# A change to a kernel

A Trainium2 kernel in raw Bass. Each change is traced through the code before it is run; then its result is given, and at the end why.

## The inputs

From the reference program:

~~~python
kernel_name = 'mk_prb_d1_jaxref_r4_5b9f2b'
~~~

The reference program's inputs, by name, type and shape:

~~~text
L0_attn_hidden_states: float32 [2, 4096, 256]
L0_attn_Wq: float32 [256, 256]
L0_attn_bq: float32 [256]
L0_attn_Wk: float32 [256, 256]
L0_attn_bk: float32 [256]
L0_attn_Wv: float32 [256, 256]
L0_attn_bv: float32 [256]
L0_attn_Wo: float32 [256, 256]
L0_attn_bo: float32 [256]
L0_ffn_Wg: float32 [8, 256, 256]
L0_ffn_Wu: float32 [8, 256, 256]
L0_ffn_Wd: float32 [8, 256, 256]
L0_ffn_Wr: float32 [256, 8]
L0_ffn_temperature: float32 [1]
~~~

## The kernel

This version passes the check below. Parts that the changes do not touch are left out, as marked.

~~~python
import concourse.bass as bass
from concourse import mybir
from contextlib import ExitStack
F32 = mybir.dt.float32
BF16 = mybir.dt.bfloat16
F32R = mybir.dt.float32r
ALU = mybir.AluOpType
ACT = mybir.ActivationFunctionType
AX = mybir.AxisListType
P = 128
B, S, D = 2, 4096, 256
H, HD = 16, 16
E, FI = 8, 256
TOK = B * S
KC = D // P
GT = 512
NG = TOK // GT
GPB = S // GT
TPG = GT // P
NT = TOK // P
HEADS = B * H
KB = S // P
QH = S // 2
QSUB = QH // GT
QT = QH // P
BANKS = S // GT
RINGB = 4
MAXIMA = 3 * BANKS // RINGB
AHEAD = 4
SUPERS = 2 * B * H
TERMS = 3 * HD
ROWSM = TERMS + 2
VC = 32
PRING = 16
STB = 3
SLOTS = KB * QSUB
DIVIDE_AT = 14
RING = 2
HELD = 4
ORDER = ((0, 1, 0), (0, 0, 1))
FIRST = 4
SCALE = HD ** -0.5
EPS = 1e-5
CENTER, LOWER, UPPER = 0.36787944117144233, 0.5 - 0.28768207245178085, 0.5
TINY = 1e-8
DMA = 16
def tools(nc, ctx):
    def sb(name, shape, dt):
        return ctx.enter_context(nc.sbuf_tensor(name, shape, dt))
    def pb(name, shape, dt):
        return ctx.enter_context(nc.psum_tensor(name, shape, dt))
    def sem(name):
        return ctx.enter_context(nc.semaphore(name))
# ... lines 54 to 61 left out
        last = nc.tensor.matmul(out, lhs[k][a], rhs[k][b], start=(n == 0), stop=(n == len(terms) - 1))
# ... lines 63 to 71 left out
        w, half = ((0, 0), (1, 0), (1, 1), (0, 1))[part_n]
        for grp in range(2):
            for term in range(3):
                head_rows(nc, c, w, 0, 0, grp, term, half * QH, QH).then_inc(c.first_in[part_n], DMA)
def setup_phase(nc, a, c):
    with ExitStack() as ctx:
        sb, pb, sem = tools(nc, ctx)
        wnat = sb("wnat", [P, 4, KC, D], F32)
        raw = [sb(f"raw{n}", [P, E, KC, FI], F32) for n in range(3)]
        wr = sb("wr", [P, KC, E], F32)
        bq, temp = sb("bq", [P, KC], F32), sb("temp", [P, 1], F32)
        psT = [pb(f"psT{i}", [P, 512], F32) for i in range(2)]
        s_w = sem("w_loaded")
        s_raw = [sem(f"experts_loaded{n}") for n in range(3)]
        s_zero = sem("zeroed")
        s_id = sem("identity_ready")
        s_const = sem("constants_ready")
        s_t = sem("weight_transposed")
        s_high = sem("high_ready")
        s_low = sem("low_ready")
        s_ehigh = sem("expert_high_ready")
        s_small = sem("small_loaded")
        ones = sb("ones", [P, 2 * S // P], F32)
        s_ones = sem("ones_set")
        s_stored = sem("ones_stored")
        block = ctx.enter_context(nc.Block())
        @block.sync
        def _(sp):
            for n, name in enumerate(("Wq", "Wk", "Wv", "Wo")):
                sp.dma_start(wnat[:, n, :, :], a[name].rearrange("(c p) i -> p c i", p=P)).then_inc(s_w, DMA)
            sp.dma_start(bq[:, :], a["bq"].rearrange("(c p) -> p c", p=P), allow_slow_non_contiguous=True).then_inc(s_small, DMA)
            sp.dma_start(c.bk[:, :], a["bk"].rearrange("(c p) -> p c", p=P), allow_slow_non_contiguous=True).then_inc(s_small, DMA)
            sp.dma_start(c.bv[:, :], a["bv"].partition_broadcast(P)).then_inc(s_small, DMA)
            sp.dma_start(c.bo[:, :], a["bo"].partition_broadcast(P)).then_inc(s_small, DMA)
            sp.dma_start(temp[:, :], a["temperature"].partition_broadcast(P)).then_inc(s_small, DMA)
            sp.dma_start(wr[:, :, :], a["Wr"].rearrange("(c p) e -> p c e", p=P)).then_inc(s_small, DMA)
            for n, name in enumerate(("Wg", "Wu", "Wd")):
                sp.dma_start(raw[n][:, :, :, :], a[name].rearrange("e (c p) i -> p e c i", p=P)).then_inc(s_raw[n], DMA)
            sp.wait_ge(s_ones, 1)
            sp.dma_start(c.ones_d.rearrange("r (x f) -> (r x) f", x=P // 2), ones[:, :]).then_inc(s_stored, DMA)
            sp.wait_ge(s_stored, DMA)
        @block.gpsimd
        def _(pool):
            nc.gpsimd.memset(c.ident[:, :], 0.0).then_inc(s_zero, 1)
            nc.gpsimd.memset(c.before[:, :, :], 1.0).then_inc(s_zero, 1)
            nc.gpsimd.memset(ones[:, :], 1.0).then_inc(s_ones, 1)
            pool.wait_ge(s_zero, 2)
            nc.gpsimd.affine_select(out=c.ident[:, :], in_=c.ident[:, :], compare_op=ALU.not_equal, fill=1.0,
                                    base=0, pattern=[[-1, P]], channel_multiplier=1).then_inc(s_id, 1)
            nc.gpsimd.affine_select(out=c.before[:, :, :], in_=c.before[:, :, :], compare_op=ALU.is_gt, fill=0.0,
                                    base=0, pattern=[[1, E], [-1, E]], channel_multiplier=0).then_inc(s_id, 1)
            pool.wait_ge(s_ehigh, 3 * 2)
            nc.gpsimd.tensor_tensor(c.experts[1][:, 2, E - 2:, :, :], raw[2][:, E - 2:, :, :], c.experts[0][:, 2, E - 2:, :, :], ALU.subtract).then_inc(s_id, 1)
        @block.tensor
        def _(pe):
            pe.wait_ge(s_id, 1)
            pe.wait_ge(s_w, 4 * DMA)
            for n in range(4):
                for i in range(KC):
                    u = KC * n + i
                    if u >= 2:
                        pe.wait_ge(s_low, u - 1)
                    for o in range(KC):
                        last = nc.tensor.transpose(psT[u % 2][:, o * P:(o + 1) * P], wnat[:, n, o, i * P:(i + 1) * P], c.ident[:, :])
                    last.then_inc(s_t, 1)
        @block.scalar
        def _(act):
            for u in range(4 * KC):
                act.wait_ge(s_t, u + 1)
                nc.scalar.activation(c.wT[u // KC][0][:, u % KC, :], psT[u % 2][:, 0:D], ACT.Identity,
                                     scale=SCALE if u < KC else 1.0).then_inc(s_high, 1)
            for n in range(3):
                act.wait_ge(s_raw[n], DMA)
                for e0 in (0, E // 2):
                    nc.scalar.activation(c.experts[0][:, n, e0:e0 + E // 2, :, :], raw[n][:, e0:e0 + E // 2, :, :], ACT.Identity).then_inc(s_ehigh, 1)
        @block.vector
        def _(dve):
            for n in range(4):
                for i in range(KC):
                    u = KC * n + i
                    dve.wait_ge(s_high, u + 1)
                    nc.vector.scalar_tensor_tensor(out=c.wT[n][1][:, i, :], in0=psT[u % 2][:, 0:D], scalar=SCALE if n == 0 else 1.0,
                                                   in1=c.wT[n][0][:, i, :].bitcast(F32), op0=ALU.mult, op1=ALU.subtract).then_inc(s_low, 1)
            dve.wait_ge(s_id, 1)
            nc.vector.memset(c.eps[:, :], EPS).then_inc(s_const, 1)
            dve.wait_ge(s_small, 6 * DMA)
            nc.vector.tensor_scalar(c.bqs[:, :], bq[:, :], SCALE, None, ALU.mult).then_inc(s_const, 1)
            nc.vector.reciprocal(c.rtemp[:, :], temp[:, :]).then_inc(s_const, 1)
            nc.vector.tensor_copy(c.wr[0][:, :, :], wr[:, :, :]).then_inc(s_const, 1)
            dve.wait_ge(s_const, 4)
            nc.vector.tensor_tensor(c.wr[1][:, :, :], wr[:, :, :], c.wr[0][:, :, :], ALU.subtract).then_inc(s_const, 1)
            for n in range(3):
                for half, e0 in enumerate((0, E // 2)):
                    e1 = E - 2 if n == 2 and e0 else e0 + E // 2
                    dve.wait_ge(s_ehigh, 2 * n + half + 1)
                    nc.vector.tensor_tensor(c.experts[1][:, n, e0:e1, :, :], raw[n][:, e0:e1, :, :], c.experts[0][:, n, e0:e1, :, :],
                                            ALU.subtract).then_inc(s_const, 1)
MISC = (("x", 0), ("x", 1), ("route", 0), ("q", 0), ("q", 1), ("k", 0), ("k", 1), ("v", 0), ("v", 1))
MISC_AFTER = {1: (0, 1), 2: (2,), 3: (3, 4), 5: (5, 6), 7: (7, 8)}
SPLITS = 2 * KC
LINKS = 25
def token_phase(nc, a, c):
    with ExitStack() as ctx:
        sb, pb, sem = tools(nc, ctx)
        x_in = [sb(f"x_in{i}", [P, TPG, D], F32) for i in range(2)]
        base = [sb(f"base{i}", [P, TPG, D], F32) for i in range(2)]
# ... lines 178 to 180 left out
        gated = [sb(f"gated{i}", [P, GT], F32) for i in range(2)]
        hraw = [sb(f"hraw{i}", [P, GT], F32) for i in range(2)]
        hid = [[sb(f"hid{i}{hl}", [P, KC, GT], F32R) for hl in range(2)] for i in range(2)]
        v_sb = [sb(f"v_sb{i}", [P, 2, D], F32) for i in range(2)]
        stats = sb("stats", [P, TPG, 6], F32)
        mv = sb("mv", [P, TPG, 2], F32)
        std = sb("std", [P, TPG], F32)
        rstd = sb("rstd", [P, TPG], F32)
# ... lines 189 to 195 left out
        down = [pb(f"down{i}", [P, 2, D], F32) for i in range(2)]
# ... lines 197 to 215 left out
        base_init = sem("base_init")
        base_stored = [sem(f"base_stored{i}") for i in range(2)]
        last_base_stored = sem("last_base_stored")
        vchain = sem("vector_chain")
        passed = sem("passed")
        block = ctx.enter_context(nc.Block())
        def rolled(engine, before, body):
            before()
            with engine.Fori(0, NG // 2 - 1) as gg:
                body(2 * gg, 0, False, True)
                body(2 * gg + 1, 1, False, True)
            body(NG - 2, 0, False, False)
            body(NG - 1, 1, True, False)
# ... lines 229 to 231 left out
        def _(sp):
            def load(g, par):
                sp.dma_start(x_in[par][:, :, :], tokens_of(a["x"], g)).then_inc(x_loaded[par], DMA)
            def store_parts(g):
                for u in range(SPLITS):
                    w, half = divmod(u, KC)
                    wait_alone(sp, misc_free, g * len(MISC) + KC + 1 + u + 1, passed)
                    sp.dma_start(c.parts_d[w, :, bass.ds((g // GPB) * D + half * P, P), bass.ds((g % GPB) * GT, GT)].rearrange("r p t -> p r t"),
                                 part[u % 2][:, :, :].bitcast(F32)).then_inc(parts_stored[u % 2], DMA)
            def store_v(g):
                for i in range(2):
                    wait_alone(sp, misc_free, g * len(MISC) + len(MISC) - 1 + i, passed)
                    sp.dma_start(c.v_d[bass.ds(g * GT + 2 * i * P, 2 * P), :].rearrange("(t p) d -> p t d", p=P),
                                 v_sb[i][:, :, :]).then_inc(v_stored[i], DMA)
            def before():
                for i in range(2):
                    sp.sem_inc(base_stored[i], DMA)
                    sp.sem_inc(parts_stored[i], DMA)
                    sp.sem_inc(v_stored[i], DMA)
                load(0, 0)
                load(1, 1)
                store_parts(0)
                store_v(0)
            def body(g, par, last, more):
                if more:
                    sp.wait_ge(xn_done, g + 1)
                    wait_alone(sp, base_init, g + 1, passed)
                    load(g + 2, par)
                if not last:
                    store_parts(g + 1)
                    store_v(g + 1)
                if last:
                    for i in range(2):
                        sp.wait_ge(parts_stored[i], (SPLITS // 2 * NG + 1) * DMA)
                    sp.wait_ge(gu_full, NG * E * KC)
                    first_head(nc, c, (0, 1))
                else:
                    wait_alone(sp, down_used, (g + 1) * E * 2 + 2, passed)
                    sp.dma_start(tokens_of(c.base_d, g), base[par][:, :, :]).then_inc(base_stored[par], DMA)
            rolled(sp, before, body)
            sp.wait_ge(last_base_stored, DMA)
            for i in range(2):
                sp.wait_ge(base_stored[i], (NG // 2 + 1 - i) * DMA)
                sp.wait_ge(parts_stored[i], (SPLITS // 2 * NG + 1) * DMA)
                sp.wait_ge(v_stored[i], (NG + 1) * DMA)
        def pieces(pair, c0=0, cols=None):
            return [[v[:, k, c0:c0 + cols if cols else None] for v in pair] for k in range(KC)]
        def tile_of(pair, t):
            return pieces(pair, t * P, P)
        @block.tensor
        def _(pe):
            def misc_unit(g, par, n, first):
                kind, i = MISC[n]
                if n >= 2 or not first:
                    pe.wait_ge(misc_free, g * len(MISC) + n - 1)
                bank = misc[(par * len(MISC) + n) % 2]
                if kind == "x":
                    pe.wait_ge(xn_done, g + 1)
                    for t in range(TPG):
                        last = nc.tensor.transpose(bank[:, t * P:(t + 1) * P], xn[:, t, i * P:(i + 1) * P], c.ident[:, :])
                elif kind == "route":
                    pe.wait_ge(misc_free, g * len(MISC) + KC)
                    for t in range(TPG):
                        last = product(nc, bank[:, t * E:(t + 1) * E], tile_of(xT[par], t), pieces(c.wr), low_low=True)
                elif kind in "qk":
                    last = product(nc, bank[:, :], pieces(c.wT["qk".index(kind)], i * P, P), pieces(xT[par]))
                else:
                    for j in range(2):
                        last = product(nc, bank[:, j * D:(j + 1) * D], tile_of(xT[par], 2 * i + j), pieces(c.wT[2]))
                last.then_inc(misc_full, 1)
            def expert(w, e, c0, cols):
                return [[v[:, w, e, k, c0:c0 + cols] for v in c.experts] for k in range(KC)]
            def gate_up(g, par, e):
                for half in range(KC):
                    pe.wait_ge(hid_ready, (g * E + e) * KC + half + 1)
                    for w, bank in ((0, gate[half]), (1, up[half])):
                        last = product(nc, bank[:, :], expert(w, e, half * P, P), pieces(xT[par]))
                    last.then_inc(gu_full, 1)
            def down_proj(g, e):
                idx = g * E + e
                pe.wait_ge(hl_ready, idx * KC + KC + 2)
                for hf in range(2):
                    pe.wait_ge(down_used, idx * 2 + hf + 1)
                    for j in range(2):
                        t = 2 * hf + j
                        last = product(nc, down[hf][:, j, :], tile_of(hid[e % 2], t), expert(2, e, 0, D))
                    last.then_inc(down_full, 1)
            def before():
                for n in range(len(MISC)):
                    misc_unit(0, 0, n, True)
            def body(g, par, last, more):
                for e in range(E):
                    gate_up(g, par, e)
                    if e:
                        down_proj(g, e - 1)
                    if not last:
                        for n in MISC_AFTER.get(e, ()):
                            misc_unit(g + 1, 1 - par, n, False)
                down_proj(g, E - 1)
            rolled(pe, before, body)
        @block.scalar
        def _(act):
            def root(g):
                act.wait_ge(stats_done, g + 1)
                nc.scalar.activation(std[:, :], mv[:, :, 1], ACT.Sqrt, bias=c.eps[:, 0:1]).then_inc(std_done, 1)
            def misc_unit(g, par, n):
                kind, i = MISC[n]
                if kind == "route":
                    act.wait_ge(misc_free, g * len(MISC) + n + 1)
                    nc.scalar.activation(rt[:, 1, :, :], rt[:, 0, :, :], ACT.Exp, scale=-1.0).then_inc(exp_given, 1)
                    act.wait_ge(dist_ready, g + 1)
                    nc.scalar.activation(rt[:, 6, :, :], rt[:, 5, :, :], ACT.Exp, scale=-1.0 / 0.1).then_inc(exp_given, 1)
                    nc.scalar.activation(rt[:, 7, :, :], rt[:, 5, :, :], ACT.Exp, scale=-1.0 / 0.3).then_inc(exp_given, 1)
                    return
                if kind == "v":
                    return
                act.wait_ge(misc_full, g * len(MISC) + n + 1)
                bank = misc[(par * len(MISC) + n) % 2]
                if kind == "x":
                    nc.scalar.activation(xT[par][0][:, i, :], bank[:, :], ACT.Identity).then_inc(xh_ready, 1)
                    return
                u = (0 if kind == "q" else KC) + i
                bias = c.bqs if kind == "q" else c.bk
                act.wait_ge(parts_stored[u % 2], (g * (SPLITS // 2) + u // 2 + 1) * DMA)
                nc.scalar.activation(part[u % 2][:, 0, :], bank[:, :], ACT.Identity, bias=bias[:, i:i + 1]).then_inc(high_given, 1)
            def before():
                root(0)
                for n in range(len(MISC)):
                    misc_unit(0, 0, n)
            def body(g, par, last, more):
                for e in range(E):
                    for half in range(KC):
                        act.wait_ge(gu_full, (g * E + e) * KC + half + 1)
                        nc.scalar.activation(gated[half][:, :], gate[half][:, :], ACT.Silu).then_inc(silu_done, 1)
                    for half in range(KC):
                        act.wait_ge(hid_ready, (g * E + e) * KC + half + 1 + 2)
                        nc.scalar.activation(hid[e % 2][0][:, half, :], hraw[half][:, :], ACT.Identity).then_inc(hh_ready, 1)
                    if not last:
                        if e == 0:
                            root(g + 1)
                        for n in MISC_AFTER.get(e, ()):
                            misc_unit(g + 1, 1 - par, n)
            rolled(act, before, body)
        @block.gpsimd
        def _(pool):
            def base_start(g, par):
                pool.wait_ge(x_loaded[par], (g // 2 + 1) * DMA)
                pool.wait_ge(base_stored[par], (g // 2 + 1) * DMA)
                for t in range(TPG):
                    ins = nc.gpsimd.tensor_tensor(base[par][:, t, :], x_in[par][:, t, :], c.bo[:, :], ALU.add)
                ins.then_inc(base_init, 1)
            def before():
                pool.sem_inc(hl_ready, 2)
                base_start(0, 0)
            def body(g, par, last, more):
                for e in range(E):
                    for half in range(KC):
                        pool.wait_ge(hh_ready, (g * E + e) * KC + half + 1)
                        nc.gpsimd.tensor_tensor(hid[e % 2][1][:, half, :], hraw[half][:, :], hid[e % 2][0][:, half, :],
                                                ALU.subtract).then_inc(hl_ready, 1)
                    if e == 0 and not last:
                        base_start(g + 1, 1 - par)
            rolled(pool, before, body)
            pool.wait_ge(down_used, NG * E * 2 + 2)
            pool.dma_start(tokens_of(c.base_d, NG - 1), base[1][:, :, :]).then_inc(last_base_stored, DMA)
        @block.vector
        def _(dve):
            def step(instruction, s, value):
                instruction.then_inc(s, 1)
                dve.wait_ge(s, value)
            def norm(g, par, first):
                dve.wait_ge(x_loaded[par], (g // 2 + 1) * DMA)
                for t in range(TPG):
                    ins = nc.vector.bn_stats(stats[:, t, :], x_in[par][:, t, :])
                ins.then_inc(vchain, 1)
                wait_alone(dve, vchain, g * LINKS + 1, passed)
                for t in range(TPG):
                    ins = nc.vector.bn_aggr(mv[:, t, :], stats[:, t, :])
                ins.then_inc(stats_done, 1)
                dve.wait_ge(std_done, g + 1)
                step(nc.vector.reciprocal(rstd[:, :], std[:, :]), vchain, g * LINKS + 2)
                if not first:
                    dve.wait_ge(misc_free, (g - 1) * len(MISC) + KC)
                for t in range(TPG):
                    ins = nc.vector.tensor_scalar(xn[:, t, :], x_in[par][:, t, :], mv[:, t, 0:1], rstd[:, t:t + 1],
                                                  ALU.subtract, ALU.mult)
                ins.then_inc(xn_done, 1)
            def route(g, par, n):
# ... lines 420 to 425 left out
                def over(v):
                    return v.unsqueeze(2).broadcast_to([P, TPG, E])
                dve.wait_ge(misc_full, g * len(MISC) + n + 1)
                bank = misc[(par * len(MISC) + n) % 2]
                nc.vector.tensor_scalar(z, bank[:, 0:TPG * E].rearrange("p (t e) -> p t e", e=E), c.rtemp[:, 0:1], None,
                                        ALU.mult).then_inc(misc_free, 1)
                dve.wait_ge(exp_given, g * 3 + 1)
                link(nc.vector.tensor_scalar(den, ez, 1.0, None, ALU.add))
                link(nc.vector.reciprocal(inh, den))
                link(nc.vector.tensor_scalar(off, inh, CENTER, None, ALU.subtract))
                nc.vector.scalar_tensor_tensor(out=dist, in0=off, scalar=-1.0, in1=off, op0=ALU.mult, op1=ALU.max).then_inc(dist_ready, 1)
                link(nc.vector.tensor_scalar(zone, inh, UPPER, None, ALU.is_le))
                link(nc.vector.scalar_tensor_tensor(out=zone, in0=inh, scalar=LOWER, in1=zone, op0=ALU.is_ge, op1=ALU.mult))
# ... lines 439 to 464 left out
                return w, rtotal, over, link, count
            def misc_unit(g, par, n):
                kind, i = MISC[n]
                if kind == "x":
                    dve.wait_ge(xh_ready, g * KC + i + 1)
                    nc.vector.tensor_tensor(xT[par][1][:, i, :], misc[(par * len(MISC) + n) % 2][:, :], xT[par][0][:, i, :],
                                            ALU.subtract).then_inc(misc_free, 1)
                elif kind == "route":
                    w, rtotal, over, link, count = route(g, par, n)
                    link(nc.vector.reciprocal(rs[:, 0, :], rtotal))
                    link(nc.vector.tensor_tensor(wts[par][:, :, :], w, over(rs[:, 0, :]), ALU.mult))
                    assert count[0] == LINKS, count
                elif kind in ("q", "k"):
                    u = (0 if kind == "q" else KC) + i
                    bias = c.bqs if kind == "q" else c.bk
                    dve.wait_ge(high_given, g * SPLITS + u + 1)
                    nc.vector.scalar_tensor_tensor(out=part[u % 2][:, 1, :], in0=misc[(par * len(MISC) + n) % 2][:, :], scalar=bias[:, i:i + 1],
                                                   in1=part[u % 2][:, 0, :].bitcast(F32), op0=ALU.add, op1=ALU.subtract).then_inc(misc_free, 1)
                elif kind == "v":
                    dve.wait_ge(misc_full, g * len(MISC) + n + 1)
                    bank = misc[(par * len(MISC) + n) % 2]
                    dve.wait_ge(v_stored[i], (g + 1) * DMA)
                    nc.vector.tensor_tensor(v_sb[i][:, :, :], bank[:, :].rearrange("p (t d) -> p t d", d=D),
                                            c.bv[:, :].unsqueeze(1).broadcast_to([P, 2, D]), ALU.add).then_inc(misc_free, 1)
            def add_expert(g, par, e):
                idx = g * E + e
                dve.wait_ge(down_used, idx * 2 + 2)
                if e == 0:
                    dve.wait_ge(base_init, g + 1)
                for hf in range(2):
                    dve.wait_ge(down_full, idx * 2 + hf + 1)
                    for j in range(2):
                        t = 2 * hf + j
                        ins = nc.vector.scalar_tensor_tensor(out=base[par][:, t, :], in0=down[hf][:, j, :], scalar=wts[par][:, t, e:e + 1],
                                                             in1=base[par][:, t, :], op0=ALU.mult, op1=ALU.add)
                    ins.then_inc(down_used, 1)
            def before():
                dve.sem_inc(hid_ready, 2)
                dve.sem_inc(down_used, 2)
                norm(0, 0, True)
                for n in range(len(MISC)):
                    misc_unit(0, 0, n)
            def body(g, par, last, more):
                for e in range(E):
                    for half in range(KC):
                        dve.wait_ge(silu_done, (g * E + e) * KC + half + 1)
                        dve.wait_ge(hl_ready, (g * E + e) * KC + half + 1)
                        nc.vector.tensor_tensor(hraw[half][:, :], gated[half][:, :], up[half][:, :], ALU.mult).then_inc(hid_ready, 1)
                    if e:
                        add_expert(g, par, e - 1)
                    if not last:
                        if e == 0:
                            norm(g + 1, 1 - par, False)
                        for n in MISC_AFTER.get(e, ()):
                            misc_unit(g + 1, 1 - par, n)
                add_expert(g, par, E - 1)
            rolled(dve, before, body)
def attention_phase(nc, a, c):
    with ExitStack() as ctx:
        sb, pb, sem = tools(nc, ctx)
# ... lines 525 to 567 left out
        QK_LOADS = 2 * 3 * 2
        V_LOADS = 4
        QK_EVERY, V_EVERY = 3, 5
        BLOCK = 2 * QT
        ROW_MOVES = P // BLOCK
        LINKS_M = 4
        SUM_STORES = 2 * QSUB
        ENDH = 2
        READ_PRE, PV_PRE = STB, PRING // QSUB
        block = ctx.enter_context(nc.Block())
# ... lines 578 to 581 left out
        WIDE = STB + 4
# ... lines 583 to 591 left out
        WHEN_IN = {0: (0, 1), QT * RINGB: (2,), QT * BANKS: (3,)}
# ... lines 593 to 608 left out
            def load(n, par, piece):
                w, rest = divmod(QK_LOADS - 1 - piece, QK_LOADS // 2)
                grp, term = divmod(rest, 3)
                head_rows(nc, c, w, par, n, grp, term, 0, S).then_inc(qk_loaded, DMA)
# ... lines 613 to 681 left out
        def _(pool):
            for t in vst:
                nc.gpsimd.memset(t[:, :, HD:HD + 1], 1.0).then_inc(v_cols, 1)
                nc.gpsimd.memset(t[:, :, HD + 1:VC], 0.0).then_inc(v_cols, 1)
            def divide(n):
                wait_alone(pool, sums_stored, ((n + 1) * 2 * SUM_STORES + 1) * DMA, passed)
                nc.gpsimd.dma_start(den[:, :], c.den_d[bass.ds(n, 1), :].rearrange("o (p f) -> (o p) f", p=P)).then_inc(den_in, DMA)
                wait_alone(pool, den_inverted, n + 1, passed)
                nc.gpsimd.dma_start(c.rden_d[bass.ds(n, 1), :].rearrange("o (p f) -> (o p) f", p=P), rden[:, :]).then_inc(rden_stored, DMA)
                nc.gpsimd.dma_start(whole[:, :], c.sums_d[bass.ds(n * HD, HD), :].rearrange("r (x t) -> r x t", t=GT)).then_inc(parts_in, DMA)
                wait_alone(pool, rden_stored, (n + 1) * DMA, passed)
                nc.gpsimd.dma_start(recs[:, :], c.rden_d[bass.ds(n, 1), :].rearrange("o (x t) -> o x t", t=GT).broadcast_to([HD, S // GT, GT])).then_inc(parts_in, DMA)
                wait_alone(pool, parts_in, (n + 1) * 2 * DMA, passed)
                nc.gpsimd.tensor_tensor(whole[:, :], whole[:, :], recs[:, :], ALU.mult).then_inc(divided, 1)
                wait_alone(pool, divided, n + 1, passed)
                nc.gpsimd.dma_start(c.attn_d[bass.ds(n * HD, HD), :].rearrange("r (x t) -> r x t", t=GT), whole[:, :]).then_inc(attn_stored, DMA)
                wait_alone(pool, attn_stored, (n + 1) * DMA, passed)
            for n in range(HEADS):
                divide(n)
# ... lines 701 to 791 left out
            def body(h0, heads, at):
                first, last = at == 0, at + heads == HEADS
                for q in range(2 * heads):
                    s, hf = 2 * h0 + q, q % 2
                    for kb in range(KB):
                        act.wait_ge(pv_done, s * KB + kb + 1)
                        for j in range(QSUB):
                            x = QSUB * kb + j
                            act.wait_ge(st_full, s * SLOTS + x + 1)
                            nc.scalar.activation(pr[:, (QSUB * kb + j) % PRING, :], score_bank(2 * at + q, x), ACT.Exp).then_inc(st_read, 1)
                        if kb == 1 and not (first and q == 0):
                            sums_kept(s - 1)
# ... lines 804 to 890 left out
def output_phase(nc, a, c):
    with ExitStack() as ctx:
        sb, pb, sem = tools(nc, ctx)
        DEEP = 4
        base = [sb(f"o_base{i}", [P, TPG, D], F32) for i in range(DEEP)]
# ... lines 896 to 901 left out
        high_ready = sem("attT_high_ready")
        low_ready = sem("attT_low_ready")
        ob_full = sem("ob_full")
        sum_ready = sem("sum_ready")
        block = ctx.enter_context(nc.Block())
# ... lines 907 to 909 left out
        def _(sp):
            for g in range(GPB):
                i, b, c0 = g % DEEP, 1, g * GT
                if g >= DEEP:
                    sp.wait_ge(low_ready, (g - DEEP + 1) * KC)
                sp.dma_start(attn[i][:, :, :], c.attn_d[b * D:(b + 1) * D, c0:c0 + GT].rearrange("(k p) t -> p k t", p=P)).then_inc(attn_in[i], DMA)
                if g >= DEEP:
                    sp.wait_ge(stored[i], (g // DEEP) * DMA)
                sp.dma_start(base[i][:, :, :], tokens_of(c.base_d, GPB + g)).then_inc(base_in[i], DMA)
            for i in range(DEEP):
                sp.wait_ge(stored[i], (GPB // DEEP) * DMA)
        @block.gpsimd
        def _(pool):
            for g in range(GPB):
                pool.wait_ge(sum_ready, g + 1)
                nc.gpsimd.dma_start(tokens_of(a["out"], GPB + g), base[g % DEEP][:, :, :]).then_inc(stored[g % DEEP], DMA)
        @block.tensor
        def _(pe):
            for g in range(GPB):
                pe.wait_ge(low_ready, (g + 1) * KC)
                if g >= 2:
                    pe.wait_ge(sum_ready, g - 1)
                for t in range(TPG):
                    last = product(nc, ob[g % 2][t // 2][:, t % 2, :], [[v[:, k, t * P:(t + 1) * P] for v in attT[g % 2]] for k in range(KC)],
                                   [[v[:, k, :] for v in c.woT] for k in range(KC)])
                last.then_inc(ob_full, 1)
        @block.scalar
        def _(act):
            for g in range(GPB):
                act.wait_ge(attn_in[g % DEEP], (g // DEEP + 1) * DMA)
                if g >= 2:
                    act.wait_ge(ob_full, g - 1)
                for k in range(KC):
                    nc.scalar.activation(attT[g % 2][0][:, k, :], attn[g % DEEP][:, k, :], ACT.Identity).then_inc(high_ready, 1)
        @block.vector
        def _(dve):
            def low(g):
                if g >= 2:
                    dve.wait_ge(ob_full, g - 1)
                for k in range(KC):
                    dve.wait_ge(high_ready, g * KC + k + 1)
                    nc.vector.tensor_tensor(attT[g % 2][1][:, k, :], attn[g % DEEP][:, k, :], attT[g % 2][0][:, k, :],
                                            ALU.subtract).then_inc(low_ready, 1)
            low(0)
            for g in range(GPB):
                if g + 1 < GPB:
                    low(g + 1)
                dve.wait_ge(ob_full, g + 1)
                dve.wait_ge(base_in[g % DEEP], (g // DEEP + 1) * DMA)
                for i in range(2):
                    ins = nc.vector.tensor_tensor(base[g % DEEP][:, 2 * i:2 * i + 2, :], ob[g % 2][i][:, :, :],
                                                  base[g % DEEP][:, 2 * i:2 * i + 2, :], ALU.add)
                ins.then_inc(sum_ready, 1)
class Kept:
    pass
def layer(nc, x, Wq, bq, Wk, bk, Wv, bv, Wo, bo, Wg, Wu, Wd, Wr, temperature, out):
# ... lines 966 to 968 left out
    c.parts_d = nc.dram_tensor("parts_d", (2, 2, B * D, S), F32, kind="Internal").ap()
    c.sums_d = nc.dram_tensor("sums_d", (B * D, S), F32, kind="Internal").ap()
    c.den_d = nc.dram_tensor("den_d", (HEADS, S), F32, kind="Internal").ap()
    c.rden_d = nc.dram_tensor("rden_d", (HEADS, S), F32, kind="Internal").ap()
    c.attn_d = nc.dram_tensor("attn_d", (B * D, S), F32, kind="Internal").ap()
    c.base_d = nc.dram_tensor("base_d", (TOK, D), F32, kind="Internal").ap()
    c.v_d = nc.dram_tensor("v_d", (TOK, D), F32, kind="Internal").ap()
    c.ones_d = nc.dram_tensor("ones_d", (2, S), F32, kind="Internal").ap()
    with ExitStack() as ctx:
        sb, _, sem = tools(nc, ctx)
        c.first_in = [sem(f"first_head_in{i}") for i in range(FIRST)]
        c.ones_in = sem("ones_in")
        c.ident = sb("ident", [P, P], F32)
        c.woT = [sb(f"woT{hl}", [P, KC, D], F32R) for hl in range(2)]
        with ExitStack() as early_ctx:
# ... lines 984 to 987 left out
            c.before = sb("before", [P, E, E], F32)
            c.bk, c.bqs = (sb(n, [P, KC], F32) for n in ("bk", "bqs"))
            c.bv, c.bo = sb("bv", [P, D], F32), sb("bo", [P, D], F32)
            c.rtemp, c.eps = (sb(n, [P, 1], F32) for n in ("rtemp", "eps"))
            setup_phase(nc, a, c)
            token_phase(nc, a, c)
            attention_phase(nc, a, c)
        output_phase(nc, a, c)
_INS = ["L0_attn_hidden_states", "L0_attn_Wq", "L0_attn_bq", "L0_attn_Wk", "L0_attn_bk", "L0_attn_Wv", "L0_attn_bv", "L0_attn_Wo",
        "L0_attn_bo", "L0_ffn_Wg", "L0_ffn_Wu", "L0_ffn_Wd", "L0_ffn_Wr", "L0_ffn_temperature"]
def kernel(**inputs):
# ... lines 999 to 1003 left out
    for name in _INS:
        arr = _np.ascontiguousarray(inputs[name])
        arrays[f"in_{name}"] = arr
        args.append(nc.dram_tensor(f"in_{name}", arr.shape, mybir.dt.from_np(arr.dtype), kind="ExternalInput").ap())
    args.append(nc.dram_tensor("out_0", (B, S, D), F32, kind="ExternalOutput").ap())
# ... lines 1009 to 1011 left out
~~~

## The check

Each version is built for the chip and then run in the instruction-level simulator with its race detector on. The run must end, and the outputs must be finite and agree with the reference within bounds. A version can fail by a data race, a semaphore race, a deadlock, NaN or inf, wrong values, a read of memory that it has not written, or a refusal by the build. The simulator fills memory that was never written with NaN and refuses most reads of bytes that still belong to an earlier tile.

## Change 1, to the kernel above

~~~diff
--- before.py
+++ after.py
@@ -73,99 +73,8 @@
         for grp in range(2):
             for term in range(3):
                 head_rows(nc, c, w, 0, 0, grp, term, half * QH, QH).then_inc(c.first_in[part_n], DMA)
-def setup_phase(nc, a, c):
-    with ExitStack() as ctx:
-        sb, pb, sem = tools(nc, ctx)
-        wnat = sb("wnat", [P, 4, KC, D], F32)
-        raw = [sb(f"raw{n}", [P, E, KC, FI], F32) for n in range(3)]
-        wr = sb("wr", [P, KC, E], F32)
-        bq, temp = sb("bq", [P, KC], F32), sb("temp", [P, 1], F32)
-        psT = [pb(f"psT{i}", [P, 512], F32) for i in range(2)]
-        s_w = sem("w_loaded")
-        s_raw = [sem(f"experts_loaded{n}") for n in range(3)]
-        s_zero = sem("zeroed")
-        s_id = sem("identity_ready")
-        s_const = sem("constants_ready")
-        s_t = sem("weight_transposed")
-        s_high = sem("high_ready")
-        s_low = sem("low_ready")
-        s_ehigh = sem("expert_high_ready")
-        s_small = sem("small_loaded")
-        ones = sb("ones", [P, 2 * S // P], F32)
-        s_ones = sem("ones_set")
-        s_stored = sem("ones_stored")
-        block = ctx.enter_context(nc.Block())
-        @block.sync
-        def _(sp):
-            for n, name in enumerate(("Wq", "Wk", "Wv", "Wo")):
-                sp.dma_start(wnat[:, n, :, :], a[name].rearrange("(c p) i -> p c i", p=P)).then_inc(s_w, DMA)
-            sp.dma_start(bq[:, :], a["bq"].rearrange("(c p) -> p c", p=P), allow_slow_non_contiguous=True).then_inc(s_small, DMA)
-            sp.dma_start(c.bk[:, :], a["bk"].rearrange("(c p) -> p c", p=P), allow_slow_non_contiguous=True).then_inc(s_small, DMA)
-            sp.dma_start(c.bv[:, :], a["bv"].partition_broadcast(P)).then_inc(s_small, DMA)
-            sp.dma_start(c.bo[:, :], a["bo"].partition_broadcast(P)).then_inc(s_small, DMA)
-            sp.dma_start(temp[:, :], a["temperature"].partition_broadcast(P)).then_inc(s_small, DMA)
-            sp.dma_start(wr[:, :, :], a["Wr"].rearrange("(c p) e -> p c e", p=P)).then_inc(s_small, DMA)
-            for n, name in enumerate(("Wg", "Wu", "Wd")):
-                sp.dma_start(raw[n][:, :, :, :], a[name].rearrange("e (c p) i -> p e c i", p=P)).then_inc(s_raw[n], DMA)
-            sp.wait_ge(s_ones, 1)
-            sp.dma_start(c.ones_d.rearrange("r (x f) -> (r x) f", x=P // 2), ones[:, :]).then_inc(s_stored, DMA)
-            sp.wait_ge(s_stored, DMA)
-        @block.gpsimd
-        def _(pool):
-            nc.gpsimd.memset(c.ident[:, :], 0.0).then_inc(s_zero, 1)
-            nc.gpsimd.memset(c.before[:, :, :], 1.0).then_inc(s_zero, 1)
-            nc.gpsimd.memset(ones[:, :], 1.0).then_inc(s_ones, 1)
-            pool.wait_ge(s_zero, 2)
-            nc.gpsimd.affine_select(out=c.ident[:, :], in_=c.ident[:, :], compare_op=ALU.not_equal, fill=1.0,
-                                    base=0, pattern=[[-1, P]], channel_multiplier=1).then_inc(s_id, 1)
-            nc.gpsimd.affine_select(out=c.before[:, :, :], in_=c.before[:, :, :], compare_op=ALU.is_gt, fill=0.0,
-                                    base=0, pattern=[[1, E], [-1, E]], channel_multiplier=0).then_inc(s_id, 1)
-            pool.wait_ge(s_ehigh, 3 * 2)
-            nc.gpsimd.tensor_tensor(c.experts[1][:, 2, E - 2:, :, :], raw[2][:, E - 2:, :, :], c.experts[0][:, 2, E - 2:, :, :], ALU.subtract).then_inc(s_id, 1)
-        @block.tensor
-        def _(pe):
-            pe.wait_ge(s_id, 1)
-            pe.wait_ge(s_w, 4 * DMA)
-            for n in range(4):
-                for i in range(KC):
-                    u = KC * n + i
-                    if u >= 2:
-                        pe.wait_ge(s_low, u - 1)
-                    for o in range(KC):
-                        last = nc.tensor.transpose(psT[u % 2][:, o * P:(o + 1) * P], wnat[:, n, o, i * P:(i + 1) * P], c.ident[:, :])
-                    last.then_inc(s_t, 1)
-        @block.scalar
-        def _(act):
-            for u in range(4 * KC):
-                act.wait_ge(s_t, u + 1)
-                nc.scalar.activation(c.wT[u // KC][0][:, u % KC, :], psT[u % 2][:, 0:D], ACT.Identity,
-                                     scale=SCALE if u < KC else 1.0).then_inc(s_high, 1)
-            for n in range(3):
-                act.wait_ge(s_raw[n], DMA)
-                for e0 in (0, E // 2):
-                    nc.scalar.activation(c.experts[0][:, n, e0:e0 + E // 2, :, :], raw[n][:, e0:e0 + E // 2, :, :], ACT.Identity).then_inc(s_ehigh, 1)
-        @block.vector
-        def _(dve):
-            for n in range(4):
-                for i in range(KC):
-                    u = KC * n + i
-                    dve.wait_ge(s_high, u + 1)
-                    nc.vector.scalar_tensor_tensor(out=c.wT[n][1][:, i, :], in0=psT[u % 2][:, 0:D], scalar=SCALE if n == 0 else 1.0,
-                                                   in1=c.wT[n][0][:, i, :].bitcast(F32), op0=ALU.mult, op1=ALU.subtract).then_inc(s_low, 1)
-            dve.wait_ge(s_id, 1)
-            nc.vector.memset(c.eps[:, :], EPS).then_inc(s_const, 1)
-            dve.wait_ge(s_small, 6 * DMA)
-            nc.vector.tensor_scalar(c.bqs[:, :], bq[:, :], SCALE, None, ALU.mult).then_inc(s_const, 1)
-            nc.vector.reciprocal(c.rtemp[:, :], temp[:, :]).then_inc(s_const, 1)
-            nc.vector.tensor_copy(c.wr[0][:, :, :], wr[:, :, :]).then_inc(s_const, 1)
-            dve.wait_ge(s_const, 4)
-            nc.vector.tensor_tensor(c.wr[1][:, :, :], wr[:, :, :], c.wr[0][:, :, :], ALU.subtract).then_inc(s_const, 1)
-            for n in range(3):
-                for half, e0 in enumerate((0, E // 2)):
-                    e1 = E - 2 if n == 2 and e0 else e0 + E // 2
-                    dve.wait_ge(s_ehigh, 2 * n + half + 1)
-                    nc.vector.tensor_tensor(c.experts[1][:, n, e0:e1, :, :], raw[n][:, e0:e1, :, :], c.experts[0][:, n, e0:e1, :, :],
-                                            ALU.subtract).then_inc(s_const, 1)
+PAIRS = 3 * E // 2
+RAW_IN = (0, 1, 2, 3, 4, 5, 0, 1, 2, 3, 4, 0)
 MISC = (("x", 0), ("x", 1), ("route", 0), ("q", 0), ("q", 1), ("k", 0), ("k", 1), ("v", 0), ("v", 1))
 MISC_AFTER = {1: (0, 1), 2: (2,), 3: (3, 4), 5: (5, 6), 7: (7, 8)}
 SPLITS = 2 * KC
@@ -182,6 +91,9 @@
         hraw = [sb(f"hraw{i}", [P, GT], F32) for i in range(2)]
         hid = [[sb(f"hid{i}{hl}", [P, KC, GT], F32R) for hl in range(2)] for i in range(2)]
         v_sb = [sb(f"v_sb{i}", [P, 2, D], F32) for i in range(2)]
+        raw_own = [sb(f"raw{i}", [P, 2, KC, FI], F32) for i in range(4)]
+        wr, bq, temp = sb("wr", [P, KC, E], F32), sb("bq", [P, KC], F32), sb("temp", [P, 1], F32)
+        ones = sb("ones", [P, 2 * S // P], F32)
         stats = sb("stats", [P, TPG, 6], F32)
         mv = sb("mv", [P, TPG, 2], F32)
         std = sb("std", [P, TPG], F32)
@@ -216,9 +128,30 @@
         base_init = sem("base_init")
         base_stored = [sem(f"base_stored{i}") for i in range(2)]
         last_base_stored = sem("last_base_stored")
+        w_loaded = [sem(f"weight_loaded{n}") for n in range(4)]
+        small_loaded = sem("small_loaded")
+        raw_loaded = [sem(f"experts_loaded{m}") for m in range(PAIRS)]
+        zeroed = sem("zeroed")
+        ident_ready = sem("identity_ready")
+        before_ready = sem("before_ready")
+        ones_set = sem("ones_set")
+        ones_stored = sem("ones_stored")
+        consts = sem("constants_ready")
+        w_turned = sem("weight_transposed")
+        w_high = sem("weight_high_ready")
+        w_low = sem("weight_low_ready")
+        e_high = sem("expert_high_ready")
+        e_low = sem("expert_low_by_vector")
+        e_low_pool = sem("expert_low_by_pool")
         vchain = sem("vector_chain")
         passed = sem("passed")
         block = ctx.enter_context(nc.Block())
+        raw = raw_own + [t[:, :, :].rearrange("p t d -> p (t d)").rearrange("p (e k i) -> p e k i", e=2, k=KC) for t in (base[1], x_in[1])]
+        wnat = [t[:, :].rearrange("p (c i) -> p c i", i=D) for t in gated + hraw]
+        def split_of(hl, m):
+            return c.experts[hl][:, m % 3, 2 * (m // 3):2 * (m // 3) + 2, :, :]
+        def turned_weight(u):
+            return down[u % 2][:, 0, :]
         def rolled(engine, before, body):
             before()
             with engine.Fori(0, NG // 2 - 1) as gg:
@@ -249,7 +182,28 @@
                     sp.sem_inc(parts_stored[i], DMA)
                     sp.sem_inc(v_stored[i], DMA)
                 load(0, 0)
+                for n, name in enumerate(("Wq", "Wk", "Wv", "Wo")):
+                    sp.dma_start(wnat[n], a[name].rearrange("(c p) i -> p c i", p=P)).then_inc(w_loaded[n], DMA)
+                sp.dma_start(wr[:, :, :], a["Wr"].rearrange("(c p) e -> p c e", p=P)).then_inc(small_loaded, DMA)
+                sp.dma_start(temp[:, :], a["temperature"].partition_broadcast(P)).then_inc(small_loaded, DMA)
+                sp.dma_start(bq[:, :], a["bq"].rearrange("(c p) -> p c", p=P), allow_slow_non_contiguous=True).then_inc(small_loaded, DMA)
+                sp.dma_start(c.bk[:, :], a["bk"].rearrange("(c p) -> p c", p=P), allow_slow_non_contiguous=True).then_inc(small_loaded, DMA)
+                sp.dma_start(c.bv[:, :], a["bv"].partition_broadcast(P)).then_inc(small_loaded, DMA)
+                sp.dma_start(c.bo[:, :], a["bo"].partition_broadcast(P)).then_inc(small_loaded, DMA)
+                for m in range(PAIRS):
+                    before_it = RAW_IN[:m].count(RAW_IN[m])
+                    if before_it:
+                        held = max(p for p in range(m) if RAW_IN[p] == RAW_IN[m])
+                        if held % 3 == 2:
+                            sp.wait_ge(e_low_pool, held // 3 + 1)
+                        else:
+                            sp.wait_ge(e_low, 2 * (held // 3) + held % 3 + 1)
+                    e0 = 2 * (m // 3)
+                    sp.dma_start(raw[RAW_IN[m]][:, :, :, :], a[("Wg", "Wu", "Wd")[m % 3]][e0:e0 + 2, :, :].rearrange("e (c p) i -> p e c i", p=P)).then_inc(raw_loaded[m], DMA)
+                sp.wait_ge(e_low_pool, 2)
                 load(1, 1)
+                sp.wait_ge(ones_set, 1)
+                sp.dma_start(c.ones_d.rearrange("r (x f) -> (r x) f", x=P // 2), ones[:, :]).then_inc(ones_stored, DMA)
                 store_parts(0)
                 store_v(0)
             def body(g, par, last, more):
@@ -269,6 +223,7 @@
                     wait_alone(sp, down_used, (g + 1) * E * 2 + 2, passed)
                     sp.dma_start(tokens_of(c.base_d, g), base[par][:, :, :]).then_inc(base_stored[par], DMA)
             rolled(sp, before, body)
+            sp.wait_ge(ones_stored, DMA)
             sp.wait_ge(last_base_stored, DMA)
             for i in range(2):
                 sp.wait_ge(base_stored[i], (NG // 2 + 1 - i) * DMA)
@@ -316,9 +271,30 @@
                         t = 2 * hf + j
                         last = product(nc, down[hf][:, j, :], tile_of(hid[e % 2], t), expert(2, e, 0, D))
                     last.then_inc(down_full, 1)
+            def turn_weight(n):
+                pe.wait_ge(w_loaded[n], DMA)
+                for i in range(KC):
+                    u = KC * n + i
+                    if u >= 2:
+                        pe.wait_ge(w_low, u - 1)
+                    for o in range(KC):
+                        last = nc.tensor.transpose(turned_weight(u)[:, o * P:(o + 1) * P], wnat[n][:, o, i * P:(i + 1) * P], c.ident[:, :])
+                    last.then_inc(w_turned, 1)
             def before():
-                for n in range(len(MISC)):
+                pe.wait_ge(ident_ready, 1)
+                turn_weight(0)
+                misc_unit(0, 0, 0, True)
+                misc_unit(0, 0, 1, True)
+                turn_weight(1)
+                turn_weight(2)
+                turn_weight(3)
+                pe.wait_ge(consts, 5)
+                for n in range(2, len(MISC)):
+                    if n == 3:
+                        pe.wait_ge(w_low, 4 * KC)
                     misc_unit(0, 0, n, True)
+                pe.wait_ge(e_low, PAIRS // 3 * 2)
+                pe.wait_ge(e_low_pool, PAIRS // 3)
             def body(g, par, last, more):
                 for e in range(E):
                     gate_up(g, par, e)
@@ -354,10 +330,33 @@
                 bias = c.bqs if kind == "q" else c.bk
                 act.wait_ge(parts_stored[u % 2], (g * (SPLITS // 2) + u // 2 + 1) * DMA)
                 nc.scalar.activation(part[u % 2][:, 0, :], bank[:, :], ACT.Identity, bias=bias[:, i:i + 1]).then_inc(high_given, 1)
+            def weight_high(n):
+                for u in (KC * n, KC * n + 1):
+                    act.wait_ge(w_turned, u + 1)
+                    nc.scalar.activation(c.wT[n][0][:, u % KC, :], turned_weight(u), ACT.Identity, scale=SCALE if n == 0 else 1.0).then_inc(w_high, 1)
+            def experts_high(ms):
+                for m in ms:
+                    act.wait_ge(raw_loaded[m], DMA)
+                    nc.scalar.activation(split_of(0, m), raw[RAW_IN[m]][:, :, :, :], ACT.Identity).then_inc(e_high, 1)
             def before():
+                act.wait_ge(consts, 1)
+                weight_high(0)
                 root(0)
-                for n in range(len(MISC)):
-                    misc_unit(0, 0, n)
+                misc_unit(0, 0, 0)
+                misc_unit(0, 0, 1)
+                weight_high(1)
+                weight_high(2)
+                weight_high(3)
+                experts_high((0, 1))
+                act.wait_ge(consts, 5)
+                misc_unit(0, 0, 2)
+                experts_high((2, 3))
+                misc_unit(0, 0, 3)
+                misc_unit(0, 0, 4)
+                experts_high((4, 5, 6))
+                misc_unit(0, 0, 5)
+                misc_unit(0, 0, 6)
+                experts_high(range(7, PAIRS))
             def body(g, par, last, more):
                 for e in range(E):
                     for half in range(KC):
@@ -382,7 +381,20 @@
                 ins.then_inc(base_init, 1)
             def before():
                 pool.sem_inc(hl_ready, 2)
+                nc.gpsimd.memset(c.ident[:, :], 0.0).then_inc(zeroed, 1)
+                nc.gpsimd.memset(c.before[:, :, :], 1.0).then_inc(zeroed, 1)
+                nc.gpsimd.memset(ones[:, :], 1.0).then_inc(ones_set, 1)
+                pool.wait_ge(zeroed, 2)
+                nc.gpsimd.affine_select(out=c.ident[:, :], in_=c.ident[:, :], compare_op=ALU.not_equal, fill=1.0,
+                                        base=0, pattern=[[-1, P]], channel_multiplier=1).then_inc(ident_ready, 1)
+                nc.gpsimd.affine_select(out=c.before[:, :, :], in_=c.before[:, :, :], compare_op=ALU.is_gt, fill=0.0,
+                                        base=0, pattern=[[1, E], [-1, E]], channel_multiplier=0).then_inc(before_ready, 1)
+                pool.wait_ge(small_loaded, 6 * DMA)
                 base_start(0, 0)
+                for m in range(2, PAIRS, 3):
+                    pool.wait_ge(e_high, m + 1)
+                    nc.gpsimd.tensor_tensor(split_of(1, m), raw[RAW_IN[m]][:, :, :, :], split_of(0, m).bitcast(F32), ALU.subtract).then_inc(e_low_pool, 1)
+                pool.wait_ge(e_low, PAIRS // 3 * 2)
             def body(g, par, last, more):
                 for e in range(E):
                     for half in range(KC):
@@ -399,7 +411,7 @@
             def step(instruction, s, value):
                 instruction.then_inc(s, 1)
                 dve.wait_ge(s, value)
-            def norm(g, par, first):
+            def norm_stats(g, par):
                 dve.wait_ge(x_loaded[par], (g // 2 + 1) * DMA)
                 for t in range(TPG):
                     ins = nc.vector.bn_stats(stats[:, t, :], x_in[par][:, t, :])
@@ -408,6 +420,7 @@
                 for t in range(TPG):
                     ins = nc.vector.bn_aggr(mv[:, t, :], stats[:, t, :])
                 ins.then_inc(stats_done, 1)
+            def norm(g, par, first):
                 dve.wait_ge(std_done, g + 1)
                 step(nc.vector.reciprocal(rstd[:, :], std[:, :]), vchain, g * LINKS + 2)
                 if not first:
@@ -486,6 +499,15 @@
                     dve.wait_ge(v_stored[i], (g + 1) * DMA)
                     nc.vector.tensor_tensor(v_sb[i][:, :, :], bank[:, :].rearrange("p (t d) -> p t d", d=D),
                                             c.bv[:, :].unsqueeze(1).broadcast_to([P, 2, D]), ALU.add).then_inc(misc_free, 1)
+            def weight_low(n):
+                for u in (KC * n, KC * n + 1):
+                    dve.wait_ge(w_high, u + 1)
+                    nc.vector.scalar_tensor_tensor(out=c.wT[n][1][:, u % KC, :], in0=turned_weight(u), scalar=SCALE if n == 0 else 1.0,
+                                                   in1=c.wT[n][0][:, u % KC, :].bitcast(F32), op0=ALU.mult, op1=ALU.subtract).then_inc(w_low, 1)
+            def experts_low(ms):
+                for m in ms:
+                    dve.wait_ge(e_high, m + 1)
+                    nc.vector.tensor_tensor(split_of(1, m), raw[RAW_IN[m]][:, :, :, :], split_of(0, m).bitcast(F32), ALU.subtract).then_inc(e_low, 1)
             def add_expert(g, par, e):
                 idx = g * E + e
                 dve.wait_ge(down_used, idx * 2 + 2)
@@ -501,9 +523,28 @@
             def before():
                 dve.sem_inc(hid_ready, 2)
                 dve.sem_inc(down_used, 2)
+                nc.vector.memset(c.eps[:, :], EPS).then_inc(consts, 1)
+                norm_stats(0, 0)
+                weight_low(0)
                 norm(0, 0, True)
-                for n in range(len(MISC)):
+                misc_unit(0, 0, 0)
+                misc_unit(0, 0, 1)
+                dve.wait_ge(small_loaded, 6 * DMA)
+                nc.vector.tensor_copy(c.wr[0][:, :, :], wr[:, :, :]).then_inc(consts, 1)
+                nc.vector.tensor_scalar(c.bqs[:, :], bq[:, :], SCALE, None, ALU.mult).then_inc(consts, 1)
+                nc.vector.reciprocal(c.rtemp[:, :], temp[:, :]).then_inc(consts, 1)
+                dve.wait_ge(consts, 4)
+                nc.vector.tensor_tensor(c.wr[1][:, :, :], wr[:, :, :], c.wr[0][:, :, :], ALU.subtract).then_inc(consts, 1)
+                weight_low(1)
+                weight_low(2)
+                weight_low(3)
+                experts_low((0, 1))
+                dve.wait_ge(before_ready, 1)
+                misc_unit(0, 0, 2)
+                experts_low((3, 4))
+                for n in range(3, len(MISC)):
                     misc_unit(0, 0, n)
+                experts_low((6, 7, 9, 10))
             def body(g, par, last, more):
                 for e in range(E):
                     for half in range(KC):
@@ -514,6 +555,7 @@
                         add_expert(g, par, e - 1)
                     if not last:
                         if e == 0:
+                            norm_stats(g + 1, 1 - par)
                             norm(g + 1, 1 - par, False)
                         for n in MISC_AFTER.get(e, ()):
                             misc_unit(g + 1, 1 - par, n)
@@ -989,7 +1031,6 @@
             c.bk, c.bqs = (sb(n, [P, KC], F32) for n in ("bk", "bqs"))
             c.bv, c.bo = sb("bv", [P, D], F32), sb("bo", [P, D], F32)
             c.rtemp, c.eps = (sb(n, [P, 1], F32) for n in ("rtemp", "eps"))
-            setup_phase(nc, a, c)
             token_phase(nc, a, c)
             attention_phase(nc, a, c)
         output_phase(nc, a, c)
~~~

### Trace

1. Hunks in order.
 - `setup_phase` is removed; `PAIRS = 12` and the 12-entry `RAW_IN` are added.
 - Token SBUF: `raw_own` (4 buffers of 4096 B per partition), `wr`, `bq`, `temp`, `ones`.
 - Fifteen semaphore names or lists. Aliases: `raw[4]` is `base[1]`, `raw[5]` is `x_in[1]`, `wnat` is `gated + hraw`, and `turned_weight(u)` is `down[u % 2][:, 0, :]`.
 - SP `before`: weight, small and 12 expert-pair loads between `load(0, 0)` and `load(1, 1)`, then the ones store; a closing wait on `ones_stored`.
 - PE: `turn_weight`, and waits on `consts`, `w_low`, `e_low`, `e_low_pool`.
 - ACT: `weight_high` and `experts_high` interleaved with the misc units.
 - Pool: constants, `base_start(0, 0)`, low parts of m = 2, 5, 8, 11.
 - DVE: `norm` is split, and `weight_low` and `experts_low` are interleaved.
 - The `setup_phase` call is dropped.

2. Waits lost with the removed block. `s_id` for the identity becomes `ident_ready` on PE. The six small loads become `small_loaded, 6 * DMA` on DVE and Pool. `s_ones` becomes `ones_set` before the ones store. `c.eps` reaches ACT through `act.wait_ge(consts, 1)` ahead of `root(0)`. `c.before` reaches DVE through `before_ready`. `c.wr` and `c.bqs` reach PE and ACT through `consts` 5: one for eps, three for the copy, scale and reciprocal, one for `wr[1]`. Each first read has its writer.

3. Can the weight turn collide in PSUM? A `down` tensor has 2·256·4 = 2048 B, one bank. For u = 0 PE writes `down[0]`, ACT waits `w_turned` 1, and DVE waits `w_high` 1. For u = 2 PE waits `w_low` 1, so both readers of `down[0]` are done. The last trip, u = 7, waits `w_low` 6, covering u = 5. `pe.wait_ge(w_low, u - 1)` closes it.

4. Could `wnat`, living in `gated` and `hraw`, be overwritten early? The first Silu waits `gu_full` 1, which PE raises after all turns. DVE writes `hraw` after `weight_low(3)`, whose `w_high` 8 follows `w_turned` 8. The weights are already consumed.

5. Could `x_in[1]` or `base[1]` be reused too soon? `x_in[1]` holds only m = 5, and `load(1, 1)` follows `sp.wait_ge(e_low_pool, 2)`, that is m = 2 and m = 5 finished; Pool's m = 5 waited `e_high` 6, so ACT's read is done too. `base[1]` holds m = 4 and then 10; Pool ends `before` with `e_low` 8, which includes m = 10, so `base_start(1, 1)` cannot touch it first.

6. Do the reuse waits name the right count? DVE order is 0, 1, 3, 4, 6, 7, 9, 10, giving `e_low` 1 to 8. m = 6 reuses m = 0: `e_low` 1. m = 7: 2. m = 8 reuses m = 2: `e_low_pool` 1. m = 9 reuses m = 3: 3. m = 10 reuses m = 4: 4. m = 11 uses buffer 0, last held by m = 6: 2·2 + 0 + 1 = 5. The counts protect the buffers.

7. Can every engine get past the first units? DVE publishes stats before `weight_low(0)`, and ACT does `weight_high(0)` before `root(0)`, so that pair closes. DVE's `experts_low((3, 4))` needs `e_high` 5. ACT reaches m = 4 after misc 2, `experts_high((2, 3))`, misc 3 and misc 4. For misc 4, PE waits `misc_free` 3, raised in DVE's route unit, which precedes `experts_low((3, 4))`. ACT's misc 3 and 4 want `parts_stored[0]` and `parts_stored[1]` at (0 + 0 + 1)·16 = 16, given by SP's `sem_inc`. So `e_low` reaches 4.

8. Which SP work lies between that point and the first parts store? SP is one instruction stream: the m loop finishes before `load(1, 1)`, the ones store and `store_parts(0)`. m = 9 and m = 10 pass on `e_low` 3 and 4. m = 11 stops at `sp.wait_ge(e_low, 5)`. The fifth increment is m = 6, in `experts_low((6, 7, 9, 10))`. DVE runs that only after `for n in range(3, len(MISC))`, meaning misc units 3 to 8.

9. Can DVE complete units 3 to 8 with SP parked there? Units 3 and 4 (q, u = 0 and 1) complete: `high_given` reaches 2. Unit 5 is k, i = 0, so u = 2, and DVE waits `high_given` 3.
 ACT runs `experts_high((4, 5, 6))`; m = 6 was loaded after `e_low` 1, so that passes. ACT then enters misc 5: `act.wait_ge(parts_stored[u % 2], (g * (SPLITS // 2) + u // 2 + 1) * DMA)`. With g = 0, SPLITS = 4, u = 2 this is `parts_stored[0]` at 32.

10. Who can supply the second 16? The initial `sem_inc` gave 16. The only other printed increment is the DMA in `store_parts`, issued by SP. The first one is `store_parts(0)`, u = 0, after the whole m loop. The cycle is: SP waits for `e_low` 5 from DVE; DVE waits for `high_given` 3 from ACT; ACT waits for `parts_stored[0]` 32 from SP.

11. Does anything break the cycle? Pool raises `e_low_pool` only, and itself waits for `e_high` 9 behind stalled ACT. PE raises neither semaphore in the cycle. `wait_alone` is left out, but SP does not reach it in `store_parts`. The old `before` on SP ran `store_parts(0)` directly after the two loads, so it had no such wait in front. No timing alters three in-order streams; the Trainium skill's hang page calls this an unsatisfiable set of semaphore waits.

12. Remaining places. New operands are SBUF fp32 or F32R on DVE, ACT and Pool, and Pool touches no PSUM. The space total cannot be formed, since token tensors are partly left out. `split_of(0, m)` reads wait on `e_high` in ACT order 0 to 11, which matches m + 1. No race was found before the stall, and expert pairs 2, 5 and 8 to 11 do not alter the cycle.

13. Weighing: the certain fault is the three-way wait in the prologue, met on every schedule before the rolled loop starts. The forecast is a hang, with SP on `e_low` 5, ACT on `parts_stored[0]` 32 and DVE on `high_given` 3.

Verdict before the run: it deadlocks (chance of passing: 3 in 100).

### Result

The version deadlocked.

~~~text
DeadlockException: Deadlock detected!
simulate(): machine quiescent with 45 timeline(s) still parked — deadlock:
  core 0 I-2745: parked on SemWait { wait: SyncWait { sync_type: semaphore, id: 116, ant_name: Some("parts_stored0"), wait_mode: sem_ge_imm, wait_value: Some(32), wait_reg: None }, receive_overhead_ns: 8 }
  core 0 I-3366: parked on SemWait { wait: SyncWait { sync_type: semaphore, id: 157, ant_name: Some("expert_high_ready"), wait_mode: sem_ge_imm, wait_value: Some(9), wait_reg: None }, receive_overhead_ns: 35 }
  core 0 I-3797: parked on SemWait { wait: SyncWait { sync_type: semaphore, id: 115, ant_name: Some("part_high_given"), wait_mode: sem_ge_imm, wait_value: Some(3), wait_reg: None }, receive_overhead_ns: 7 }
  core 0 I-458: parked on SemWait { wait: SyncWait { sync_type: semaphore, id: 112, ant_name: Some("misc_free"), wait_mode: sem_ge_imm, wait_value: Some(6), wait_reg: None }, receive_overhead_ns: 29 }
[cut]
~~~

## Trying a fix

Step 10 found this cycle; `parts_stored0` 32 is ACT's side, `part_high_given` 3 DVE's; SP's `e_low` 5 is not in the cut message. A repair must raise `e_low` 5 before DVE's unit 5; moving pair 6 there keeps the `e_low` order and every reuse count.

~~~diff
--- before.py
+++ after.py
@@ -544,6 +544,8 @@
                 experts_low((3, 4))
                 for n in range(3, len(MISC)):
+                    if n == 5:
+                        experts_low((6,))
                     misc_unit(0, 0, n)
-                experts_low((6, 7, 9, 10))
+                experts_low((7, 9, 10))
             def body(g, par, last, more):
                 for e in range(E):
~~~

ACT raises `e_high` 7 before its unit 5, so DVE can finish pair 6 after units 3 and 4. SP then loads pair 11, passes `e_low_pool` 2 and reaches `store_parts(0)`, whose first store needs only `misc_free` 4. Pairs 7, 9 and 10 have no waiter ahead of the stores. No count or space changes. The remaining risk is a race in the reused buffers or a left-out line, hidden until now by the stall; a pass is likely. Chance of passing: 88 in 100.

The patched version passed the check.

The run confirms that the cycle is gone and that no race or wrong value shows behind it; on a chip the patched version was not run. The patch cures the fault: `e_low` 5 now depends on no store. It gives up DVE's freedom to finish units 5 to 8 before pair 6, and keeps the rest of the change. The try's "must raise `e_low` 5 before DVE's unit 5" is too strong: loading m = 11 after `store_parts(0)` would break the cycle too, though that is untried.

## Why change 1 failed

The rule, from the code, is that a wait must not precede, in one stream, the work its producers need. Before the change, the experts were split in `setup_phase`, whose loads reused no buffer, and SP's token `before` went from its two loads to `store_parts(0)`. A chip would hang too: the waits fail on every schedule.

The trace in hindsight. The forecast was right, by the real cause. Steps 8 to 10 decided it, and the message's values 32, 3 and 9 agree. False steps: step 11, "Pool raises `e_low_pool` only": it also raises `hl_ready`, `zeroed`, `ones_set`, `ident_ready`, `before_ready` and `base_init`, none in the cycle. Step 12, "New operands are SBUF": `turned_weight(u)`, read by ACT and DVE, lies in PSUM (`down`). Step 12, "8 to 11 do not alter the cycle": m = 11 is the load at which SP parks, as step 8 itself says. The `wait_alone` body, left out, was not needed for the stall. Space, an open doubt in step 12, did not stop the build. The code past the stall ran in the patched version, which passed with the race detector on.

To carry over. When setup loads are moved ahead of a stream's first stores, follow each buffer-reuse wait to the producer's place in its engine's order, and check that nothing before that place needs, directly or through another engine, a store or other work queued behind the wait.
